# A change to a kernel

A Trainium2 kernel in Tile for eight cores. Each change is traced through the code before it is run; then its result is given, and at the end why.

## The reference

~~~python
import numpy as np
import jax
import jax.numpy as jnp
def _softmax(x, axis=-1):
    return jax.nn.softmax(x, axis=axis)
def _gelu(x):
    return jax.nn.gelu(x, approximate=True)
def _silu(x):
    return jax.nn.silu(x)
def _sigmoid(x):
    return jax.nn.sigmoid(x)
def _layernorm(x, axis=-1, eps=1e-05):
    m = jnp.mean(x, axis=axis, keepdims=True)
    v = jnp.var(x, axis=axis, keepdims=True)
    return (x - m) / jnp.sqrt(v + eps)
def _scatter_add(tgt, idx, src, axis=0):
    return tgt.at[idx].add(src)
def _segment_sum(src, seg, n):
    return jax.ops.segment_sum(src, seg, n)
kernel_name = 'mk_conv_preact_d1_conv_nchw384_r2_1af4f1'
def setup_float32(seed: int=0):
    np.random.seed(seed)
    _w = jnp.asarray
    def _rec_inputs():
        import jax
        import jax.numpy as jnp
        _gk = jax.random.key(0)
        x = -0.0003483 + 1 * jax.random.normal(jax.random.fold_in(_gk, 1), (16, 192, 48, 48), jnp.float32)
        return x
    x = _rec_inputs()
    def _L0_conv_setup():
        import jax, jax.numpy as jnp
        import numpy as np
        EPS = 1e-12
        key = jax.random.key(0)
        k1, k2, k3 = jax.random.split(key, 3)
        b, c, H, W = (16, 192, 48, 48)
        heads = 8
        x = jax.random.normal(k1, (b, c, H, W), dtype=jnp.float32)
        w_qkv = jax.random.normal(k2, (c, 3 * c), dtype=jnp.float32) / np.sqrt(c)
        temperature = jnp.ones((1, heads, 1, 1), dtype=jnp.float32)
        w_out = jax.random.normal(k3, (c, c), dtype=jnp.float32) / np.sqrt(c)
        b_out = jnp.zeros((c,), dtype=jnp.float32)
        return {'x': x, 'w_qkv': w_qkv, 'temperature': temperature, 'w_out': w_out, 'b_out': b_out}
    _L0_conv_all = _L0_conv_setup()
    _L0_conv_in = {k: v for k, v in _L0_conv_all.items() if k in ('w_qkv', 'temperature', 'w_out', 'b_out')}
    del _L0_conv_all
    return {'x': x, 'L0_conv_w_qkv': _L0_conv_in['w_qkv'], 'L0_conv_temperature': _L0_conv_in['temperature'], 'L0_conv_w_out': _L0_conv_in['w_out'], 'L0_conv_b_out': _L0_conv_in['b_out']}
def reference_float32(x, L0_conv_w_qkv, L0_conv_temperature, L0_conv_w_out, L0_conv_b_out):
    import jax
    import jax.numpy as jnp
    def _L0_conv_ref(x, w_qkv, temperature, w_out, b_out):
        import jax, jax.numpy as jnp
        import numpy as np
        EPS = 1e-12
        b, c, H, W = x.shape
        h = temperature.shape[1]
        d = c // h
        n = H * W
        xt = x.reshape(b, c, n).transpose(0, 2, 1)
        qkv = xt @ w_qkv
        q, k, v = jnp.split(qkv, 3, axis=-1)
        q = q.reshape(b, n, h, d).transpose(0, 2, 1, 3)
        k = k.reshape(b, n, h, d).transpose(0, 2, 3, 1)
        v = v.reshape(b, n, h, d).transpose(0, 2, 1, 3)
        q = q / jnp.maximum(jnp.sqrt(jnp.sum(q * q, axis=-2, keepdims=True)), EPS)
        k = k / jnp.maximum(jnp.sqrt(jnp.sum(k * k, axis=-1, keepdims=True)), EPS)
        k = k * temperature
        attn = jnp.einsum('bhpn,bhnq->bhpq', k, q)
        attn = jax.nn.softmax(attn, axis=-1)
        out = jnp.einsum('bhnp,bhpq->bhnq', v, attn)
        out = out.transpose(0, 2, 1, 3).reshape(b, n, c)
        out = out @ w_out + b_out
        out = out.transpose(0, 2, 1).reshape(b, c, H, W)
        return out
    def _gn(v, G=32, eps=1e-05):
        B_, C_, H_, W_ = v.shape
        g = v.reshape(B_, G, C_ // G, H_, W_)
        m = jnp.mean(g, axis=(2, 3, 4), keepdims=True)
        s = jnp.var(g, axis=(2, 3, 4), keepdims=True)
        return ((g - m) / jnp.sqrt(s + eps)).reshape(v.shape)
    def _ln_c(v, eps=1e-06):
        m = jnp.mean(v, axis=1, keepdims=True)
        s = jnp.var(v, axis=1, keepdims=True)
        return (v - m) / jnp.sqrt(s + eps)
    def _ln_t(v, eps=1e-05):
        m = jnp.mean(v, axis=-1, keepdims=True)
        s = jnp.var(v, axis=-1, keepdims=True)
        return (v - m) / jnp.sqrt(s + eps)
    def _to_tokens(v):
        B_, C_, H_, W_ = v.shape
        return v.reshape(B_, C_, H_ * W_).transpose(0, 2, 1)
    def _from_tokens(t, like):
        B_, C_, H_, W_ = like.shape
        return t.transpose(0, 2, 1).reshape(B_, C_, H_, W_)
    x = x + _L0_conv_ref(_gn(x), L0_conv_w_qkv, L0_conv_temperature, L0_conv_w_out, L0_conv_b_out)
    return x
_drawn_inputs = setup_float32
def setup_float32(seed=0):
    import zlib
    import numpy as np
    out = dict(_drawn_inputs(seed))
    spreads = {'L0_conv_temperature': (1.0, 0.2), 'L0_conv_b_out': (0.0, 0.1)}
    factors = {}
    for name, (base, spread) in spreads.items():
        noise = np.random.default_rng([zlib.crc32(name.encode()), seed]).standard_normal(out[name].shape)
        drawn = base * np.exp(spread * noise) if base else spread * noise
        out[name] = jnp.asarray(drawn.astype(out[name].dtype))
    for name, factor in factors.items():
        out[name] = (out[name] * factor).astype(out[name].dtype)
    return out
def setup_inputs():
    return {k: jnp.asarray(v).astype(jnp.bfloat16) for k, v in setup_float32(0).items()}
def reference(**inputs):
    out = reference_float32(**{k: v.astype(jnp.float32) for k, v in inputs.items()})
    return jax.tree.map(lambda v: v.astype(jnp.bfloat16), out)
~~~

## The kernel

This version passes the check below.

~~~python
import numpy as np
import ml_dtypes
from concourse import mybir
from concourse import bass
from concourse.libnrt import (
    PhysicalAddress,
    get_dma_mask_from_physical,
    logical_to_physical_core_id,
)
BF = mybir.dt.bfloat16
F32 = mybir.dt.float32
ALU = mybir.AluOpType
ACTF = mybir.ActivationFunctionType
ENG = mybir.EngineType
AX = mybir.AxisListType
PSUM = bass.MemoryType.PSUM
NB = 2
N = 2304
CH = 96
NBLK = N // 128
CUTS = [0, 256, 768, 1280, 1792, N]
PIECES = len(CUTS) - 1
LSC = 2.0**24
BIG = 2.0**46
ROWK = float(np.sqrt(1.0 / (72.0 * N)))
def input_shard_spec():
    return {"x": (("core_a", "core_b", "hbm"), None, None, None)}
def _senders(arm):
    base = arm.logical - arm.logical % 8
    dst = logical_to_physical_core_id(base, arm.node_id_4)
    masks = {}
    for r in range(1, 8):
        src = logical_to_physical_core_id(base + r, arm.node_id_4)
        masks[r] = get_dma_mask_from_physical(src, dst)
    pa = PhysicalAddress.from_phys(dst, node_id=arm.node_id_4)
    return masks, dict(pid=pa.pnc, routing_id=pa.rid)
def _constants(nc):
    ident = np.eye(CH, dtype=np.float32)
    grp = np.arange(CH) // 6
    same = (grp[:, None] == grp[None, :]).astype(np.float32)
    f32 = np.concatenate([ident, same / (6.0 * N)], axis=1)
    hsel = (np.arange(CH)[None, :] // 24 == np.arange(4)[:, None]).astype(np.float32)
    b16 = np.zeros((CH, 5 * CH), np.float32)
    b16[:, 0:CH] = same
    b16[:, CH : 2 * CH] = same - 12.0 * ident
    b16[0, 2 * CH : 3 * CH] = 1.0
    b16[1:5, 2 * CH : 3 * CH] = hsel
    for t in range(2):
        b16[0, (3 + t) * CH : (4 + t) * CH] = -BIG
        b16[1:5, (3 + t) * CH : (4 + t) * CH] = BIG * hsel
    bf = lambda a: np.ascontiguousarray(a).astype(ml_dtypes.bfloat16)
    return (
        nc.inline_tensor(bf(ident), name="tab_id"),
        nc.inline_tensor(np.ascontiguousarray(f32), name="tab_f32"),
        nc.inline_tensor(bf(b16), name="tab_b16"),
    )
def kernel(tc, ins, outs):
    nc = tc.nc
    x, wqkv, temp = ins["x"], ins["L0_conv_w_qkv"], ins["L0_conv_temperature"]
    wout, bout = ins["L0_conv_w_out"], ins["L0_conv_b_out"]
    xv = x.rearrange("b (t p) h w -> b p t (h w)", t=2)
    ov = outs[0].rearrange("b (t p) h w -> b p t (h w)", t=2)
    tab_i, tab_f, tab_b = _constants(nc)
    with (
        tc.sbuf_pool(name="cst", bufs=1) as cst,
        tc.sbuf_pool(name="big", bufs=1) as big,
        tc.sbuf_pool(name="wk", bufs=2) as wk,
        tc.tile_pool(name="ps", bufs=2, space=PSUM) as ps,
    ):
        recv = []
        for b in range(NB):
            for p in range(PIECES):
                w = CUTS[p + 1] - CUTS[p]
                recv.append([big.tile([CH, 2, w], BF, name=f"recv{b}_{p}_{r}") for r in range(7)])
        flat = [t for row in recv for t in row]
        nc.scalar.preload_act_table_set("natural_log_exp_and_others")
        xs = [big.tile([CH, 2, N], BF, name=f"x{b}") for b in range(NB)]
        for a, e in ((0, 256), (256, 512), (512, 1024), (1024, 1536), (1536, 2048), (2048, N)):
            nc.sync.dma_start(out=xs[0][:, :, a:e], in_=xv[0, :, :, a:e])
        identb = cst.tile([CH, CH], BF, name="identb")
        nc.scalar.dma_start(out=identb[:], in_=tab_i[:])
        tf = cst.tile([CH, 2 * CH], F32, name="tf")
        nc.sync.dma_start(out=tf[:], in_=tab_f[:])
        tb = cst.tile([CH, 5 * CH], BF, name="tb")
        nc.sync.dma_start(out=tb[:], in_=tab_b[:])
        wsb = cst.tile([CH, 2, 576], BF, name="wsb")
        nc.sync.dma_start(out=wsb[:], in_=wqkv.rearrange("(t p) j -> p t j", t=2))
        tmp = cst.tile([CH, 8], BF, name="tmp")
        bo = cst.tile([1, 192], BF, name="bo")
        with nc.allow_non_contiguous_dma(reason="eight values on every partition"):
            nc.gpsimd.dma_start(
                out=tmp[:], in_=temp.rearrange("a h c d -> a (h c d)").to_broadcast([CH, 8])
            )
        nc.gpsimd.dma_start(out=bo[:], in_=bout.rearrange("(a j) -> a j", a=1))
        wo = cst.tile([CH, 2, 192], BF, name="wo")
        nc.sync.dma_start(out=wo[:], in_=wout.rearrange("(t p) j -> p t j", t=2))
        for a, e in ((0, N // 2), (N // 2, N)):
            nc.sync.dma_start(out=xs[1][:, :, a:e], in_=xv[1, :, :, a:e])
        pid = nc.sync.partition_id()
        identf = tf[:, 0:CH]
        bd = tf[:, CH : 2 * CH]
        rowc = tb[:, 0 : 2 * CH].rearrange("p (k c) -> p k c", k=2)
        warm = cst.tile([128, 256], BF, name="warm")
        nc.vector.memset(warm[:], 0.0)
        xts = []
        for b in range(NB):
            xt = big.tile([128, NBLK, 193], BF, name=f"xt{b}")
            nc.vector.memset(xt[:, :, 192:193], 1.0)
            xts.append(xt)
        ones = cst.tile([CH, CH], BF, name="ones")
        nc.gpsimd.memset(ones[:], 1.0)
        epsc = cst.tile([CH, 3], F32, name="epsc")
        nc.gpsimd.memset(epsc[:, 0:1], 1e-5)
        nc.gpsimd.memset(epsc[:, 1:2], float(np.log(2.0) * 12))
        nc.gpsimd.memset(epsc[:, 2:3], 2.0**-63)
        res = [
            [big.tile([CH, 2, CUTS[p + 1] - CUTS[p]], BF, name=f"res{b}_{p}") for p in range(PIECES)]
            for b in range(NB)
        ]
        wvt = cst.tile([CH, 2, 192], BF, name="wvt")
        wkt = cst.tile([CH, 2, 192], BF, name="wkt")
        for i in range(2):
            nc.gpsimd.tensor_tensor(
                wkt[:, i].rearrange("p (h d) -> p h d", h=8),
                wsb[:, i, 192:384].rearrange("p (h d) -> p h d", h=8),
                tmp[:].rearrange("p (h a) -> p h a", a=1).to_broadcast([CH, 8, 24]),
                ALU.mult,
            )
        gt = [None, None]
        def gram_unit(b, k, m, eng):
            xt = xts[b]
            if k == 0:
                gt[b] = ps.tile([CH, 386], F32, name=f"g{b}", tag="g", bufs=2)
            g = gt[b]
            pt = ps.tile([128, 4, 2, CH], BF, name="pt", tag="py", bufs=2)
            def tr():
                for j in range(m):
                    for t in range(2):
                        nc.tensor.transpose(
                            pt[:, j, t, :],
                            xs[b][:, t, (k + j) * 128 : (k + j + 1) * 128],
                            identb[:],
                        )
            def ev():
                dst = xt[:, k : k + m, 0:192]
                src = pt[:, 0:m].rearrange("p m t c -> p m (t c)")
                if eng == "v":
                    nc.vector.tensor_copy(dst, src)
                else:
                    nc.scalar.copy(dst, src)
            def mm():
                for j in range(k, k + m):
                    sp = j == NBLK - 1
                    nc.tensor.matmul(
                        g[:, 0:193], lhsT=xt[:, j, 0:CH], rhs=xt[:, j], start=j == 0, stop=sp,
                        skip_group_check=True,
                    )
                    nc.tensor.matmul(
                        g[:, 289:386], lhsT=xt[:, j, CH:192], rhs=xt[:, j, CH:193],
                        start=False, stop=sp, skip_group_check=True,
                    )
            return tr, ev, mm
        def weights():
            pv = ps.tile([CH, 2, 2, CH], BF, name="pv", tag="t", bufs=2)
            for t in range(2):
                for ct in range(2):
                    nc.tensor.transpose(
                        pv[:, t, ct, :],
                        wsb[:, ct, 384 + CH * t : 384 + CH * (t + 1)],
                        identb[:],
                    )
            nc.scalar.copy(wvt[:].rearrange("p t (c k) -> p t c k", c=2), pv[:])
        def chain(b, fill):
            g = gt[b]
            sb = wk.tile([CH, 2], BF, name="sb")
            st = wk.tile([CH, 2, 2], F32, name="st")
            junk = wk.tile([CH, CH], BF, name="junk")
            raw = wk.tile([CH, CH], F32, name="raw")
            scol = g[:, 192:386].rearrange("p (t c) -> p t c", t=2)[:, :, 0:1]
            scol = bass_cols(g)
            nc.vector.tensor_copy(sb[:], scol)
            nc.scalar.copy(raw[:], g[:, CH:192])
            nc.vector.tensor_copy(st[:, 0, :], scol)
            for t in range(2):
                nc.vector.scalar_tensor_tensor(
                    junk[:], g[:, 289 * t : 289 * t + CH], 1.0, identf, ALU.mult, ALU.mult,
                    accum_out=st[:, 1, t : t + 1],
                )
            rp = ps.tile([1, 2, 2, CH], F32, name="rp", tag="sm", bufs=2)
            for t in range(2):
                nc.tensor.matmul(
                    rp[:, :, t, :], lhsT=sb[:, t : t + 1], rhs=rowc, start=True, stop=True,
                    skip_group_check=True,
                )
            nc.tensor.matmul(
                g[:, 193:289], lhsT=raw[:], rhs=identf, start=False, stop=False,
                skip_group_check=True,
            )
            so = ps.tile([CH, 2, 2], F32, name="so", tag="sm", bufs=2)
            nc.tensor.matmul(so[:], lhsT=bd, rhs=st[:], start=True, stop=True)
            rw = wk.tile([1, 2, 2, CH], BF, name="rw")
            nc.scalar.activation(rw[:], rp[:], ACTF.Copy, scale=ROWK)
            fill("v")
            dv = wk.tile([CH, 2], F32, name="dv")
            mv = wk.tile([CH, 2], F32, name="mv")
            nm = wk.tile([CH, 2], BF, name="nm")
            nc.vector.tensor_scalar(mv[:], so[:, 0, :], -1.0, None, ALU.mult)
            nc.vector.scalar_tensor_tensor(
                dv[:], mv[:], -1.0, mv[:], ALU.mult, ALU.mult
            )
            nc.vector.tensor_tensor(dv[:], dv[:], so[:, 1, :], ALU.add)
            nc.scalar.activation(dv[:], dv[:], ACTF.Ln, bias=epsc[:, 0:1])
            nc.scalar.activation(dv[:], dv[:], ACTF.Exp, scale=-0.5)
            nc.vector.tensor_copy(nm[:], mv[:])
            fill("v")
            for k in range(2):
                ra, rb = rw[:, k], rw[:, 1 - k]
                rbf = rb.rearrange("p t c -> p (t c)")
                nc.tensor.matmul(
                    g[:, 0:192], lhsT=ra[:, 0], rhs=rbf, start=False, stop=False,
                    skip_group_check=True,
                )
                nc.tensor.matmul(
                    g[:, 193:289], lhsT=ra[:, 1], rhs=rb[:, 0], start=False, stop=False,
                    skip_group_check=True,
                )
                nc.tensor.matmul(
                    g[:, 289:385], lhsT=ra[:, 1], rhs=rb[:, 1], start=False, stop=k == 1,
                    skip_group_check=True,
                )
            gs = wk.tile([CH, 2, 192], BF, name="gs")
            nc.vector.tensor_scalar(gs[:, 0], g[:, 0:192], dv[:, 0:1], None, ALU.mult)
            nc.scalar.mul(gs[:, 1], g[:, 193:385], dv[:, 1:2])
            fill("a")
            tq = wk.tile([CH, 2, 192], BF, name="tq")
            pr = wk.tile([CH, 2, 384], BF, name="pr")
            pts = []
            for i in range(2):
                pt = ps.tile([CH, 384], F32, name="ptt", tag="t", bufs=2)
                for j in range(2):
                    nc.tensor.matmul(
                        pt[:], lhsT=gs[:, j, CH * i : CH * (i + 1)], rhs=wsb[:, j, 0:384],
                        start=j == 0, stop=j == 1,
                    )
                pts.append(pt)
            sp = ps.tile([CH, 386], F32, name="sp", tag="sm", bufs=2)
            nc.tensor.matmul(
                sp[:, 0:192], lhsT=tb[0:5, 2 * CH : 3 * CH], rhs=tb[0:5, 3 * CH : 5 * CH],
                start=True, stop=False, skip_group_check=True,
            )
            for i in range(2):
                nc.scalar.mul(tq[:, i], pts[i][:, 0:192], dv[:, i : i + 1])
                nc.vector.scalar_tensor_tensor(
                    pr[:, i], pts[i][:], dv[:, i : i + 1], wsb[:, i, 0:384], ALU.mult, ALU.mult
                )
            fill("a")
            for i in range(2):
                for t in range(2):
                    nc.tensor.matmul(
                        sp[:, CH * t : CH * (t + 1)],
                        lhsT=wkt[:, i, CH * t : CH * (t + 1)],
                        rhs=tq[:, i, CH * t : CH * (t + 1)],
                        start=False, stop=False, skip_group_check=True,
                    )
            for i in range(2):
                nc.tensor.matmul(
                    sp[:, 192:384], lhsT=ones[:], rhs=pr[:, i, 0:192],
                    start=False, stop=False, skip_group_check=True,
                )
                for t in range(2):
                    nc.tensor.matmul(
                        sp[:, 384 + t : 385 + t],
                        lhsT=pr[:, i, 192 + CH * t : 192 + CH * (t + 1)], rhs=ones[:, 0:1],
                        start=False, stop=(i == 1 and t == 1), skip_group_check=True,
                    )
            fill("v")
            nr = wk.tile([CH, 194], F32, name="nr")
            nc.scalar.activation(nr[:], sp[:, 192:386], ACTF.Ln, scale=LSC, bias=epsc[:, 2:3])
            nc.scalar.activation(nr[:], nr[:], ACTF.Exp, scale=-0.5, bias=epsc[:, 1:2])
            rk = wk.tile([CH, 2], F32, name="rk")
            nrk = wk.tile([CH, 2], F32, name="nrk")
            lo = wk.tile([CH, 2, CH], F32, name="lo")
            lj = wk.tile([CH, 2, CH], F32, name="lj")
            ng = wk.tile([CH, 2], F32, name="ng")
            ex = wk.tile([CH, 2, CH], BF, name="ex")
            sm = wk.tile([CH, 2], F32, name="smx")
            aa = wk.tile([CH, 2, CH], BF, name="aa")
            nc.vector.tensor_scalar(nrk[:], nr[:, 192:194], 1e12, -1.0, ALU.min, ALU.mult)
            nc.vector.scalar_tensor_tensor(
                lo[:].rearrange("p t c -> p (t c)"), nr[:, 0:192], 1e12, sp[:, 0:192],
                ALU.min, ALU.mult,
            )
            nc.vector.tensor_scalar(rk[:], nr[:, 192:194], 1e12, None, ALU.min)
            fill("a")
            for t in range(2):
                nc.vector.tensor_scalar(
                    lj[:, t], lo[:, t], nrk[:, t : t + 1], None, ALU.mult, ALU.min,
                    accum_out=ng[:, t : t + 1],
                )
                nc.scalar.activation(
                    ex[:, t], lo[:, t], ACTF.Exp, scale=rk[:, t : t + 1],
                    bias=ng[:, t : t + 1], accum_out=sm[:, t : t + 1],
                )
            for t in range(2):
                nc.vector.reciprocal(sm[:, t : t + 1], sm[:, t : t + 1])
                nc.vector.tensor_scalar(aa[:, t], ex[:, t], sm[:, t : t + 1], None, ALU.mult)
            fill("v")
            cp = ps.tile([CH, 2, 192], F32, name="cp", tag="sm", bufs=2)
            for t in range(2):
                nc.tensor.matmul(
                    cp[:, t], lhsT=aa[:, t], rhs=wvt[:, t], start=True, stop=True,
                    skip_group_check=True,
                )
            ct = wk.tile([CH, 2, 192], BF, name="ct")
            nc.scalar.copy(ct[:, 0], cp[:, 0])
            nc.vector.tensor_copy(ct[:, 1], cp[:, 1])
            fill("a")
            ms = wk.tile([CH, 2, 192], BF, name="ms")
            mp = ps.tile([CH, 2, 192], F32, name="mp", tag="t", bufs=2)
            for i in range(2):
                for t in range(2):
                    nc.tensor.matmul(
                        mp[:, i], lhsT=ct[:, t, CH * i : CH * (i + 1)], rhs=wo[:, t],
                        start=t == 0, stop=t == 1, skip_group_check=True,
                    )
            nc.vector.tensor_scalar(ms[:, 0], mp[:, 0], dv[:, 0:1], None, ALU.mult)
            nc.scalar.mul(ms[:, 1], mp[:, 1], dv[:, 1:2])
            fill("v")
            bp = ps.tile([CH, 2], F32, name="bp", tag="sm", bufs=2)
            for t in range(2):
                nc.tensor.matmul(
                    bp[:, t : t + 1], lhsT=bo[:, CH * t : CH * (t + 1)], rhs=ones[0:1, 0:1],
                    start=True, stop=False, skip_group_check=True,
                )
                for i in range(2):
                    nc.tensor.matmul(
                        bp[:, t : t + 1], lhsT=ms[:, i, CH * t : CH * (t + 1)],
                        rhs=nm[:, i : i + 1], start=False, stop=i == 1, skip_group_check=True,
                    )
            bias = wk.tile([CH, 2], F32, name="bias")
            nc.vector.tensor_copy(bias[:], bp[:])
            outp[b] = (ms, bias)
        def bass_cols(g):
            return g[:, 192:386:193]
        outp = [None, None]
        def apply(b, p):
            ms, bias = outp[b]
            rt = res[b][p]
            lo, hi = CUTS[p], CUTS[p + 1]
            w = hi - lo
            ys = []
            for t in range(2):
                y = ps.tile([CH, 512], F32, name="y", tag="py", bufs=2)
                for i in range(2):
                    nc.tensor.matmul(
                        y[:, 0:w], lhsT=ms[:, i, CH * t : CH * (t + 1)], rhs=xs[b][:, i, lo:hi],
                        start=i == 0, stop=(i == 1 and t == 0),
                    )
                if t:
                    nc.tensor.matmul(
                        y[:, 0:w], lhsT=identb[:], rhs=xs[b][:, t, lo:hi], start=False, stop=True,
                    )
                ys.append(y)
            nc.vector.scalar_tensor_tensor(
                rt[:, 0], ys[0][:, 0:w], bias[:, 0:1], xs[b][:, 0, lo:hi], ALU.add, ALU.add
            )
            nc.scalar.activation(rt[:, 1], ys[1][:, 0:w], ACTF.Identity, bias=bias[:, 1:2])
        def send(cc, b, p):
            s = b * PIECES + p
            for arm in tc.SwitchCoreId([ENG.Pool], n=256):
                masks, to = _senders(arm)
                r = arm.logical % 8
                if r:
                    far = masks[r] != 0xFFFF
                    cc.remote_dma(
                        recv[s][r - 1][:], res[b][p][:], remote_sem=cc.sems[2 * s + far],
                        dma_engine_mask=masks[r], **to,
                    )
                else:
                    if s == 0:
                        cc.wait_entry_barrier(synchronizes=[])
                    for far in range(2):
                        rs = [q for q in masks if (masks[q] != 0xFFFF) == bool(far)]
                        cc.wait_inc(
                            cc.sems[2 * s + far],
                            sum(bin(masks[q]).count("1") for q in rs),
                            acquire=[recv[s][q - 1][:] for q in rs],
                        )
        def store(b, p, rs):
            s = b * PIECES + p
            lo, hi = CUTS[p], CUTS[p + 1]
            for r in rs:
                src = recv[s][r - 1] if r else res[b][p]
                nc.sync.dma_start(out=ov[2 * r + b, :, :, lo:hi], in_=src[:], cond=(pid == 0))
        with tc.collective(
            replica_groups=[list(range(8))], shared_outs=[t[:] for t in flat],
            sems=2 * NB * PIECES,
        ) as cc:
            with tc.manual_schedule(engines={ENG.PE, ENG.DVE, ENG.Activation}):
                wp = ps.tile([128, 256], F32, name="wp", tag="t", bufs=2)
                for _ in range(8):
                    nc.tensor.matmul(wp[:], lhsT=warm[:, 0:128], rhs=warm[:], start=True, stop=True)
                k, prev = 0, None
                for m in (2, 2, 4, 4, 4, 2):
                    tr, ev, mm = gram_unit(0, k, m, "v")
                    tr()
                    ev()
                    if prev:
                        prev()
                    prev = mm
                    k += m
                prev()
                weights()
                units = [gram_unit(1, 2 * u, 2, "v") for u in range(0)]
                state = dict(u=0, prev=None)
                def fill0(eng):
                    if state["prev"]:
                        state["prev"]()
                        state["prev"] = None
                    if state["u"] < NBLK // 2:
                        tr, ev, mm = gram_unit(1, 2 * state["u"], 2, eng)
                        tr()
                        ev()
                        state["prev"] = mm
                        state["u"] += 1
                chain(0, fill0)
                todo = list(range(PIECES))
                def piece(b):
                    p = todo.pop(0)
                    apply(b, p)
                    send(cc, b, p)
                    store(b, p, range(8))
                piece(0)
                piece(0)
                while state["prev"] or state["u"] < NBLK // 2:
                    fill0("a")
                cnt = [0]
                def fill1(eng):
                    cnt[0] += 1
                    if todo and cnt[0] % 2 == 0:
                        piece(0)
                chain(1, fill1)
                while todo:
                    piece(0)
                todo = list(range(PIECES))
                while todo:
                    piece(1)
~~~

## The check

Each version is built for the chip and then run in the instruction-level simulator with its race detector on. The run must end, and the outputs must be finite and agree with the reference within bounds. A version can fail by a data race, a semaphore race, a deadlock, NaN or inf, wrong values, a read of memory that it has not written, or a refusal by the build. The simulator fills memory that was never written with NaN and refuses most reads of bytes that still belong to an earlier tile. Tile gives a tile its slot at its first write; tiles of one tag take their slots in the order in which the code first writes them, while other ready work may be reordered; a deadlock over slots is found when the kernel is built. The race detector takes semaphore waits and drains, with what follows from them, as order. Queue order serves between TensorE's matmuls and transposes, except in the row-tile case below; on another engine it does not order a compute instruction's write after an earlier compute instruction's read, whatever the distance. It also counts as data races, when nothing orders them, two engines on one PSUM bank and 32-partition quadrant, reads included; two matmuls from different row tiles of one tiling mode into one bank and quadrant; and two Pool instructions in which different Q7 cores both read or both write the same 16 partitions, the cores being counted from each operand's start partition. A wait on an engine's compute instruction covers its earlier compute instructions. Most reads of SBUF or PSUM bytes last written under another tensor's name are refused, padding included.

## Change 1, to the kernel above

~~~diff
--- before.py
+++ after.py
@@ -20,6 +20,7 @@
 NBLK = N // 128
 CUTS = [0, 256, 768, 1280, 1792, N]
 PIECES = len(CUTS) - 1
+GROUPS = ((1, 2, 3), (4, 5, 6, 7))
 LSC = 2.0**24
 BIG = 2.0**46
 ROWK = float(np.sqrt(1.0 / (72.0 * N)))
@@ -59,7 +60,7 @@
     x, wqkv, temp = ins["x"], ins["L0_conv_w_qkv"], ins["L0_conv_temperature"]
     wout, bout = ins["L0_conv_w_out"], ins["L0_conv_b_out"]
     xv = x.rearrange("b (t p) h w -> b p t (h w)", t=2)
-    ov = outs[0].rearrange("b (t p) h w -> b p t (h w)", t=2)
+    ov = outs[0].rearrange("(r b) (t p) h w -> b p r t (h w)", b=NB, t=2)
     tab_i, tab_f, tab_b = _constants(nc)
     with (
         tc.sbuf_pool(name="cst", bufs=1) as cst,
@@ -71,7 +72,7 @@
         for b in range(NB):
             for p in range(PIECES):
                 w = CUTS[p + 1] - CUTS[p]
-                recv.append([big.tile([CH, 2, w], BF, name=f"recv{b}_{p}_{r}") for r in range(7)])
+                recv.append([big.tile([CH, len(g), 2, w], BF, name=f"recv{b}_{p}_{g[0]}") for g in GROUPS])
         flat = [t for row in recv for t in row]
         nc.scalar.preload_act_table_set("natural_log_exp_and_others")
         xs = [big.tile([CH, 2, N], BF, name=f"x{b}") for b in range(NB)]
@@ -126,158 +127,174 @@
                 tmp[:].rearrange("p (h a) -> p h a", a=1).to_broadcast([CH, 8, 24]),
                 ALU.mult,
             )
-        gt = [None, None]
-        def gram_unit(b, k, m, eng):
-            xt = xts[b]
-            if k == 0:
-                gt[b] = ps.tile([CH, 386], F32, name=f"g{b}", tag="g", bufs=2)
-            g = gt[b]
-            pt = ps.tile([128, 4, 2, CH], BF, name="pt", tag="py", bufs=2)
-            def tr():
-                for j in range(m):
+        ga, gb = [None, None], [None, None]
+        class Unit:
+            def __init__(self, b, k, m):
+                self.b, self.k, self.m = b, k, m
+            def tr(self):
+                self.pt = ps.tile([128, 2, 2, CH], BF, name="pt", tag="py", bufs=2)
+                for j in range(self.m):
                     for t in range(2):
                         nc.tensor.transpose(
-                            pt[:, j, t, :],
-                            xs[b][:, t, (k + j) * 128 : (k + j + 1) * 128],
+                            self.pt[:, j, t, :],
+                            xs[self.b][:, t, (self.k + j) * 128 : (self.k + j + 1) * 128],
                             identb[:],
                         )
-            def ev():
-                dst = xt[:, k : k + m, 0:192]
-                src = pt[:, 0:m].rearrange("p m t c -> p m (t c)")
+            def ev(self, eng):
+                dst = xts[self.b][:, self.k : self.k + self.m, 0:192]
+                src = self.pt[:, 0 : self.m].rearrange("p m t c -> p m (t c)")
                 if eng == "v":
                     nc.vector.tensor_copy(dst, src)
                 else:
                     nc.scalar.copy(dst, src)
-            def mm():
-                for j in range(k, k + m):
+            def mm(self):
+                b, xt = self.b, xts[self.b]
+                if self.k == 0:
+                    ga[b] = ps.tile([CH, 193], F32, name="ga", tag="ga", bufs=1)
+                    gb[b] = ps.tile([CH, 193], F32, name="gb", tag="gb", bufs=1)
+                for j in range(self.k, self.k + self.m):
                     sp = j == NBLK - 1
                     nc.tensor.matmul(
-                        g[:, 0:193], lhsT=xt[:, j, 0:CH], rhs=xt[:, j], start=j == 0, stop=sp,
+                        ga[b][:], lhsT=xt[:, j, 0:CH], rhs=xt[:, j], start=j == 0, stop=sp,
                         skip_group_check=True,
                     )
                     nc.tensor.matmul(
-                        g[:, 289:386], lhsT=xt[:, j, CH:192], rhs=xt[:, j, CH:193],
-                        start=False, stop=sp, skip_group_check=True,
-                    )
-            return tr, ev, mm
-        def weights():
-            pv = ps.tile([CH, 2, 2, CH], BF, name="pv", tag="t", bufs=2)
+                        gb[b][:, CH:193], lhsT=xt[:, j, CH:192], rhs=xt[:, j, CH:193],
+                        start=j == 0, stop=sp, skip_group_check=True,
+                    )
+        units = [[Unit(b, 2 * u, 2) for u in range(NBLK // 2)] for b in range(NB)]
+        def dummy(k, w=128):
+            for _ in range(k):
+                nc.tensor.matmul(
+                    wp[:, 0:w], lhsT=warm[:, 0:128], rhs=warm[:, 0:w], start=True, stop=True
+                )
+        def pv_tr():
+            pv[0] = ps.tile([CH, 2, 2, CH], BF, name="pv", tag="py", bufs=2)
             for t in range(2):
                 for ct in range(2):
                     nc.tensor.transpose(
-                        pv[:, t, ct, :],
+                        pv[0][:, t, ct, :],
                         wsb[:, ct, 384 + CH * t : 384 + CH * (t + 1)],
                         identb[:],
                     )
-            nc.scalar.copy(wvt[:].rearrange("p t (c k) -> p t c k", c=2), pv[:])
-        def chain(b, fill):
-            g = gt[b]
+        def pv_ev():
+            nc.vector.tensor_copy(wvt[:].rearrange("p t (c k) -> p t c k", c=2), pv[0][:])
+        pv = [None]
+        def chain(b, at):
+            a, bb = ga[b], gb[b]
             sb = wk.tile([CH, 2], BF, name="sb")
             st = wk.tile([CH, 2, 2], F32, name="st")
             junk = wk.tile([CH, CH], BF, name="junk")
             raw = wk.tile([CH, CH], F32, name="raw")
-            scol = g[:, 192:386].rearrange("p (t c) -> p t c", t=2)[:, :, 0:1]
-            scol = bass_cols(g)
-            nc.vector.tensor_copy(sb[:], scol)
-            nc.scalar.copy(raw[:], g[:, CH:192])
-            nc.vector.tensor_copy(st[:, 0, :], scol)
-            for t in range(2):
-                nc.vector.scalar_tensor_tensor(
-                    junk[:], g[:, 289 * t : 289 * t + CH], 1.0, identf, ALU.mult, ALU.mult,
-                    accum_out=st[:, 1, t : t + 1],
-                )
+            nc.scalar.copy(raw[:], a[:, CH:192])
+            nc.scalar.copy(sb[:, 0:1], a[:, 192:193])
+            nc.vector.tensor_copy(st[:, 0, 1:2], bb[:, 192:193])
+            nc.vector.scalar_tensor_tensor(
+                junk[:], bb[:, CH:192], 1.0, identf, ALU.mult, ALU.mult, accum_out=st[:, 1, 1:2]
+            )
+            nc.scalar.copy(sb[:, 1:2], bb[:, 192:193])
+            nc.vector.tensor_copy(st[:, 0, 0:1], a[:, 192:193])
+            nc.vector.scalar_tensor_tensor(
+                junk[:], a[:, 0:CH], 1.0, identf, ALU.mult, ALU.mult, accum_out=st[:, 1, 0:1]
+            )
+            at("stats")
+            nc.tensor.matmul(
+                bb[:, 0:CH], lhsT=raw[:], rhs=identf, start=False, stop=False,
+                skip_group_check=True,
+            )
             rp = ps.tile([1, 2, 2, CH], F32, name="rp", tag="sm", bufs=2)
             for t in range(2):
                 nc.tensor.matmul(
                     rp[:, :, t, :], lhsT=sb[:, t : t + 1], rhs=rowc, start=True, stop=True,
                     skip_group_check=True,
                 )
-            nc.tensor.matmul(
-                g[:, 193:289], lhsT=raw[:], rhs=identf, start=False, stop=False,
-                skip_group_check=True,
-            )
             so = ps.tile([CH, 2, 2], F32, name="so", tag="sm", bufs=2)
             nc.tensor.matmul(so[:], lhsT=bd, rhs=st[:], start=True, stop=True)
             rw = wk.tile([1, 2, 2, CH], BF, name="rw")
             nc.scalar.activation(rw[:], rp[:], ACTF.Copy, scale=ROWK)
-            fill("v")
+            at("so")
             dv = wk.tile([CH, 2], F32, name="dv")
-            mv = wk.tile([CH, 2], F32, name="mv")
+            mq = wk.tile([CH, 2], F32, name="mq")
             nm = wk.tile([CH, 2], BF, name="nm")
-            nc.vector.tensor_scalar(mv[:], so[:, 0, :], -1.0, None, ALU.mult)
-            nc.vector.scalar_tensor_tensor(
-                dv[:], mv[:], -1.0, mv[:], ALU.mult, ALU.mult
-            )
-            nc.vector.tensor_tensor(dv[:], dv[:], so[:, 1, :], ALU.add)
-            nc.scalar.activation(dv[:], dv[:], ACTF.Ln, bias=epsc[:, 0:1])
+            for t in range(2):
+                nc.vector.tensor_scalar(
+                    mq[:, t : t + 1], so[:, 0, t : t + 1], so[:, 0, t : t + 1],
+                    so[:, 1, t : t + 1], ALU.mult, ALU.subtract,
+                )
+            nc.vector.tensor_scalar(nm[:], so[:, 0, :], -1.0, None, ALU.mult)
+            nc.scalar.activation(dv[:], mq[:], ACTF.Ln, scale=-1.0, bias=epsc[:, 0:1])
             nc.scalar.activation(dv[:], dv[:], ACTF.Exp, scale=-0.5)
-            nc.vector.tensor_copy(nm[:], mv[:])
-            fill("v")
+            at("var")
             for k in range(2):
                 ra, rb = rw[:, k], rw[:, 1 - k]
-                rbf = rb.rearrange("p t c -> p (t c)")
-                nc.tensor.matmul(
-                    g[:, 0:192], lhsT=ra[:, 0], rhs=rbf, start=False, stop=False,
-                    skip_group_check=True,
-                )
-                nc.tensor.matmul(
-                    g[:, 193:289], lhsT=ra[:, 1], rhs=rb[:, 0], start=False, stop=False,
-                    skip_group_check=True,
-                )
-                nc.tensor.matmul(
-                    g[:, 289:385], lhsT=ra[:, 1], rhs=rb[:, 1], start=False, stop=k == 1,
-                    skip_group_check=True,
+                nc.tensor.matmul(
+                    a[:, 0:192], lhsT=ra[:, 0], rhs=rb.rearrange("p t c -> p (t c)"),
+                    start=False, stop=k == 1, skip_group_check=True,
+                )
+                nc.tensor.matmul(
+                    bb[:, 0:192], lhsT=ra[:, 1], rhs=rb.rearrange("p t c -> p (t c)"),
+                    start=False, stop=k == 1, skip_group_check=True,
                 )
             gs = wk.tile([CH, 2, 192], BF, name="gs")
-            nc.vector.tensor_scalar(gs[:, 0], g[:, 0:192], dv[:, 0:1], None, ALU.mult)
-            nc.scalar.mul(gs[:, 1], g[:, 193:385], dv[:, 1:2])
-            fill("a")
-            tq = wk.tile([CH, 2, 192], BF, name="tq")
-            pr = wk.tile([CH, 2, 384], BF, name="pr")
-            pts = []
-            for i in range(2):
-                pt = ps.tile([CH, 384], F32, name="ptt", tag="t", bufs=2)
-                for j in range(2):
-                    nc.tensor.matmul(
-                        pt[:], lhsT=gs[:, j, CH * i : CH * (i + 1)], rhs=wsb[:, j, 0:384],
-                        start=j == 0, stop=j == 1,
-                    )
-                pts.append(pt)
+            nc.vector.tensor_scalar(gs[:, 0], a[:, 0:192], dv[:, 0:1], None, ALU.mult)
+            nc.scalar.mul(gs[:, 1], bb[:, 0:192], dv[:, 1:2])
+            dw = wk.tile([CH, 2, 384], BF, name="dw")
+            dk = wk.tile([CH, 2, 192], BF, name="dk")
+            for i in (1, 0):
+                nc.vector.tensor_scalar(
+                    dw[:, i], wsb[:, i, 0:384], dv[:, i : i + 1], None, ALU.mult
+                )
+                nc.scalar.mul(dk[:, i], wkt[:, i], dv[:, i : i + 1])
+            at("gs")
+            tk = ps.tile([CH, 2, 192], F32, name="tk", tag="t", bufs=2)
+            tp = ps.tile([CH, 2, 192], F32, name="tp", tag="t", bufs=2)
+            for dst, c in ((tk, 192), (tp, 0)):
+                for i in range(2):
+                    for j in range(2):
+                        nc.tensor.matmul(
+                            dst[:, i], lhsT=gs[:, j, CH * i : CH * (i + 1)],
+                            rhs=wsb[:, j, c : c + 192], start=j == 0, stop=j == 1,
+                            skip_group_check=True,
+                        )
             sp = ps.tile([CH, 386], F32, name="sp", tag="sm", bufs=2)
             nc.tensor.matmul(
                 sp[:, 0:192], lhsT=tb[0:5, 2 * CH : 3 * CH], rhs=tb[0:5, 3 * CH : 5 * CH],
                 start=True, stop=False, skip_group_check=True,
             )
-            for i in range(2):
-                nc.scalar.mul(tq[:, i], pts[i][:, 0:192], dv[:, i : i + 1])
-                nc.vector.scalar_tensor_tensor(
-                    pr[:, i], pts[i][:], dv[:, i : i + 1], wsb[:, i, 0:384], ALU.mult, ALU.mult
-                )
-            fill("a")
+            at("T")
+            tq = wk.tile([CH, 2, 192], BF, name="tq")
+            prk = wk.tile([CH, 2, 192], BF, name="prk")
+            prq = wk.tile([CH, 2, 192], BF, name="prq")
+            for i in range(2):
+                nc.vector.tensor_tensor(prk[:, i], tk[:, i], dw[:, i, 192:384], ALU.mult)
+            for i in range(2):
+                nc.scalar.copy(tq[:, i], tp[:, i])
+                nc.vector.tensor_tensor(prq[:, i], tq[:, i], dw[:, i, 0:192], ALU.mult)
+            at("pr")
             for i in range(2):
                 for t in range(2):
                     nc.tensor.matmul(
+                        sp[:, 384 + t : 385 + t],
+                        lhsT=prk[:, i, CH * t : CH * (t + 1)], rhs=ones[:, 0:1],
+                        start=False, stop=False, skip_group_check=True,
+                    )
+            for i in range(2):
+                for t in range(2):
+                    nc.tensor.matmul(
                         sp[:, CH * t : CH * (t + 1)],
-                        lhsT=wkt[:, i, CH * t : CH * (t + 1)],
+                        lhsT=dk[:, i, CH * t : CH * (t + 1)],
                         rhs=tq[:, i, CH * t : CH * (t + 1)],
                         start=False, stop=False, skip_group_check=True,
                     )
             for i in range(2):
                 nc.tensor.matmul(
-                    sp[:, 192:384], lhsT=ones[:], rhs=pr[:, i, 0:192],
-                    start=False, stop=False, skip_group_check=True,
-                )
-                for t in range(2):
-                    nc.tensor.matmul(
-                        sp[:, 384 + t : 385 + t],
-                        lhsT=pr[:, i, 192 + CH * t : 192 + CH * (t + 1)], rhs=ones[:, 0:1],
-                        start=False, stop=(i == 1 and t == 1), skip_group_check=True,
-                    )
-            fill("v")
+                    sp[:, 192:384], lhsT=ones[:], rhs=prq[:, i],
+                    start=False, stop=i == 1, skip_group_check=True,
+                )
+            at("norm")
             nr = wk.tile([CH, 194], F32, name="nr")
             nc.scalar.activation(nr[:], sp[:, 192:386], ACTF.Ln, scale=LSC, bias=epsc[:, 2:3])
             nc.scalar.activation(nr[:], nr[:], ACTF.Exp, scale=-0.5, bias=epsc[:, 1:2])
-            rk = wk.tile([CH, 2], F32, name="rk")
             nrk = wk.tile([CH, 2], F32, name="nrk")
             lo = wk.tile([CH, 2, CH], F32, name="lo")
             lj = wk.tile([CH, 2, CH], F32, name="lj")
@@ -285,26 +302,26 @@
             ex = wk.tile([CH, 2, CH], BF, name="ex")
             sm = wk.tile([CH, 2], F32, name="smx")
             aa = wk.tile([CH, 2, CH], BF, name="aa")
-            nc.vector.tensor_scalar(nrk[:], nr[:, 192:194], 1e12, -1.0, ALU.min, ALU.mult)
+            at("rn")
             nc.vector.scalar_tensor_tensor(
                 lo[:].rearrange("p t c -> p (t c)"), nr[:, 0:192], 1e12, sp[:, 0:192],
                 ALU.min, ALU.mult,
             )
-            nc.vector.tensor_scalar(rk[:], nr[:, 192:194], 1e12, None, ALU.min)
-            fill("a")
+            nc.vector.tensor_scalar(nrk[:], nr[:, 192:194], 1e12, -1.0, ALU.min, ALU.mult)
             for t in range(2):
                 nc.vector.tensor_scalar(
                     lj[:, t], lo[:, t], nrk[:, t : t + 1], None, ALU.mult, ALU.min,
                     accum_out=ng[:, t : t + 1],
                 )
                 nc.scalar.activation(
-                    ex[:, t], lo[:, t], ACTF.Exp, scale=rk[:, t : t + 1],
+                    ex[:, t], lj[:, t], ACTF.Exp, scale=-1.0,
                     bias=ng[:, t : t + 1], accum_out=sm[:, t : t + 1],
                 )
+            at("exp")
             for t in range(2):
                 nc.vector.reciprocal(sm[:, t : t + 1], sm[:, t : t + 1])
                 nc.vector.tensor_scalar(aa[:, t], ex[:, t], sm[:, t : t + 1], None, ALU.mult)
-            fill("v")
+            at("aa")
             cp = ps.tile([CH, 2, 192], F32, name="cp", tag="sm", bufs=2)
             for t in range(2):
                 nc.tensor.matmul(
@@ -312,27 +329,28 @@
                     skip_group_check=True,
                 )
             ct = wk.tile([CH, 2, 192], BF, name="ct")
-            nc.scalar.copy(ct[:, 0], cp[:, 0])
-            nc.vector.tensor_copy(ct[:, 1], cp[:, 1])
-            fill("a")
+            for t in range(2):
+                nc.scalar.copy(ct[:, t], cp[:, t])
+            at("ct")
             ms = wk.tile([CH, 2, 192], BF, name="ms")
-            mp = ps.tile([CH, 2, 192], F32, name="mp", tag="t", bufs=2)
+            mps = [ps.tile([CH, 192], F32, name="mp", tag="t", bufs=2) for _ in range(2)]
+            for t in range(2):
+                for i in range(2):
+                    nc.tensor.matmul(
+                        mps[i][:], lhsT=ct[:, t, CH * i : CH * (i + 1)], rhs=wo[:, t],
+                        start=t == 0, stop=t == 1, skip_group_check=True,
+                    )
+            at("mp")
+            nc.vector.tensor_scalar(ms[:, 0], mps[0][:], dv[:, 0:1], None, ALU.mult)
+            nc.scalar.mul(ms[:, 1], mps[1][:], dv[:, 1:2])
+            bp = ps.tile([CH, 2], F32, name="bp", tag="sm", bufs=2)
+            for t in range(2):
+                nc.tensor.matmul(
+                    bp[:, t : t + 1], lhsT=bo[:, CH * t : CH * (t + 1)], rhs=ones[0:1, 0:1],
+                    start=t == 0, stop=False, skip_group_check=True,
+                )
             for i in range(2):
                 for t in range(2):
-                    nc.tensor.matmul(
-                        mp[:, i], lhsT=ct[:, t, CH * i : CH * (i + 1)], rhs=wo[:, t],
-                        start=t == 0, stop=t == 1, skip_group_check=True,
-                    )
-            nc.vector.tensor_scalar(ms[:, 0], mp[:, 0], dv[:, 0:1], None, ALU.mult)
-            nc.scalar.mul(ms[:, 1], mp[:, 1], dv[:, 1:2])
-            fill("v")
-            bp = ps.tile([CH, 2], F32, name="bp", tag="sm", bufs=2)
-            for t in range(2):
-                nc.tensor.matmul(
-                    bp[:, t : t + 1], lhsT=bo[:, CH * t : CH * (t + 1)], rhs=ones[0:1, 0:1],
-                    start=True, stop=False, skip_group_check=True,
-                )
-                for i in range(2):
                     nc.tensor.matmul(
                         bp[:, t : t + 1], lhsT=ms[:, i, CH * t : CH * (t + 1)],
                         rhs=nm[:, i : i + 1], start=False, stop=i == 1, skip_group_check=True,
@@ -340,8 +358,6 @@
             bias = wk.tile([CH, 2], F32, name="bias")
             nc.vector.tensor_copy(bias[:], bp[:])
             outp[b] = (ms, bias)
-        def bass_cols(g):
-            return g[:, 192:386:193]
         outp = [None, None]
         def apply(b, p):
             ms, bias = outp[b]
@@ -365,83 +381,89 @@
                 rt[:, 0], ys[0][:, 0:w], bias[:, 0:1], xs[b][:, 0, lo:hi], ALU.add, ALU.add
             )
             nc.scalar.activation(rt[:, 1], ys[1][:, 0:w], ACTF.Identity, bias=bias[:, 1:2])
-        def send(cc, b, p):
+        def send(b, p):
             s = b * PIECES + p
             for arm in tc.SwitchCoreId([ENG.Pool], n=256):
                 masks, to = _senders(arm)
                 r = arm.logical % 8
                 if r:
-                    far = masks[r] != 0xFFFF
+                    g = int(r in GROUPS[1])
                     cc.remote_dma(
-                        recv[s][r - 1][:], res[b][p][:], remote_sem=cc.sems[2 * s + far],
-                        dma_engine_mask=masks[r], **to,
-                    )
-                else:
-                    if s == 0:
-                        cc.wait_entry_barrier(synchronizes=[])
-                    for far in range(2):
-                        rs = [q for q in masks if (masks[q] != 0xFFFF) == bool(far)]
-                        cc.wait_inc(
-                            cc.sems[2 * s + far],
-                            sum(bin(masks[q]).count("1") for q in rs),
-                            acquire=[recv[s][q - 1][:] for q in rs],
-                        )
-        def store(b, p, rs):
+                        recv[s][g][:, r - GROUPS[g][0]], res[b][p][:],
+                        remote_sem=cc.sems[2 * s + g], dma_engine_mask=masks[r], **to,
+                    )
+                elif s == 0:
+                    cc.wait_entry_barrier(synchronizes=[])
+        def collect(b, p, g):
             s = b * PIECES + p
+            for arm in tc.SwitchCoreId([ENG.Pool], n=256):
+                masks, to = _senders(arm)
+                if arm.logical % 8 == 0:
+                    cc.wait_inc(
+                        cc.sems[2 * s + g], sum(bin(masks[q]).count("1") for q in GROUPS[g]),
+                        acquire=[recv[s][g][:]],
+                    )
             lo, hi = CUTS[p], CUTS[p + 1]
-            for r in rs:
-                src = recv[s][r - 1] if r else res[b][p]
-                nc.sync.dma_start(out=ov[2 * r + b, :, :, lo:hi], in_=src[:], cond=(pid == 0))
+            for t in range(2):
+                nc.sync.dma_start(
+                    out=ov[b][:, GROUPS[g][0] : GROUPS[g][-1] + 1, t, lo:hi],
+                    in_=recv[s][g][:, :, t, :], cond=(pid == 0),
+                )
+        def own(b, p):
+            lo, hi = CUTS[p], CUTS[p + 1]
+            nc.sync.dma_start(out=ov[b][:, 0, :, lo:hi], in_=res[b][p][:], cond=(pid == 0))
+        def piece(b, p):
+            apply(b, p)
+            send(b, p)
+        U = units[1]
+        hooks0 = {
+            "stats": lambda: (U[0].tr(), dummy(2)),
+            "so": lambda: (U[1].tr(), dummy(4), U[0].ev("a")),
+            "var": lambda: U[1].ev("v"),
+            "gs": lambda: (dummy(6), U[2].tr()),
+            "T": lambda: (U[0].mm(),),
+            "pr": lambda: U[2].ev("a"),
+            "norm": lambda: (U[1].mm(), U[3].tr(), U[2].mm(), U[4].tr(), U[3].ev("v")),
+            "rn": lambda: (U[4].ev("a"), U[3].mm(), pv_tr(), pv_ev()),
+            "exp": lambda: (U[5].tr(), U[4].mm(), U[6].tr(), U[5].ev("v"), U[5].mm()),
+            "aa": lambda: U[6].ev("v"),
+            "ct": lambda: (U[7].tr(), U[6].mm(), U[7].ev("v"), U[8].tr(), U[8].ev("a")),
+            "mp": lambda: U[7].mm(),
+        }
+        hooks1 = {
+            "stats": lambda: piece(0, 2),
+            "var": lambda: None,
+            "T": lambda: piece(0, 3),
+            "rn": lambda: piece(0, 4),
+        }
         with tc.collective(
             replica_groups=[list(range(8))], shared_outs=[t[:] for t in flat],
             sems=2 * NB * PIECES,
         ) as cc:
-            with tc.manual_schedule(engines={ENG.PE, ENG.DVE, ENG.Activation}):
+            with tc.manual_schedule(engines={ENG.PE, ENG.DVE, ENG.Activation, ENG.Pool, ENG.SP}):
                 wp = ps.tile([128, 256], F32, name="wp", tag="t", bufs=2)
-                for _ in range(8):
-                    nc.tensor.matmul(wp[:], lhsT=warm[:, 0:128], rhs=warm[:], start=True, stop=True)
-                k, prev = 0, None
-                for m in (2, 2, 4, 4, 4, 2):
-                    tr, ev, mm = gram_unit(0, k, m, "v")
-                    tr()
-                    ev()
+                dummy(10, 256)
+                prev = None
+                for u in units[0]:
+                    u.tr()
+                    u.ev("v")
                     if prev:
-                        prev()
-                    prev = mm
-                    k += m
-                prev()
-                weights()
-                units = [gram_unit(1, 2 * u, 2, "v") for u in range(0)]
-                state = dict(u=0, prev=None)
-                def fill0(eng):
-                    if state["prev"]:
-                        state["prev"]()
-                        state["prev"] = None
-                    if state["u"] < NBLK // 2:
-                        tr, ev, mm = gram_unit(1, 2 * state["u"], 2, eng)
-                        tr()
-                        ev()
-                        state["prev"] = mm
-                        state["u"] += 1
-                chain(0, fill0)
-                todo = list(range(PIECES))
-                def piece(b):
-                    p = todo.pop(0)
-                    apply(b, p)
-                    send(cc, b, p)
-                    store(b, p, range(8))
-                piece(0)
-                piece(0)
-                while state["prev"] or state["u"] < NBLK // 2:
-                    fill0("a")
-                cnt = [0]
-                def fill1(eng):
-                    cnt[0] += 1
-                    if todo and cnt[0] % 2 == 0:
-                        piece(0)
-                chain(1, fill1)
-                while todo:
-                    piece(0)
-                todo = list(range(PIECES))
-                while todo:
-                    piece(1)
+                        prev.mm()
+                    prev = u
+                prev.mm()
+                chain(0, lambda k: hooks0.get(k, lambda: None)())
+                piece(0, 0)
+                piece(0, 1)
+                U[8].mm()
+                chain(1, lambda k: hooks1.get(k, lambda: None)())
+                for p in range(PIECES):
+                    piece(1, p)
+                for b, seq in (
+                    (0, "O0 O1 N0 O2 N1 O3 F0 N2 O4 N3 F1 N4 F2 F3 F4"),
+                    (1, "O0 N0 O1 N1 F0 O2 N2 F1 O3 N3 F2 O4 N4 F3 F4"),
+                ):
+                    for k, p in ((e[0], int(e[1])) for e in seq.split()):
+                        if k == "O":
+                            own(b, p)
+                        else:
+                            collect(b, p, int(k == "F"))
~~~

### Trace

1. The hunks in order.
   - `GROUPS` is new: senders 1–3 and 4–7.
   - `ov` becomes a `b p r t (h w)` view.
   - `recv` becomes two tiles per piece, `[96, 3, 2, w]` and `[96, 4, 2, w]`.
   - The `g` tag (2 slots) becomes `ga` and `gb` (1 slot each). `Unit` allocates `pt` inside `tr`, and `pv` moves from tag `t` to `py`.
   - `chain` gets separate Gram banks, `mq`, `dw`, `dk`, `tk`/`tp`, `prk`/`prq`. `Exp` now reads `lj`. There are two `mp` tiles and a single start in `bp`.
   - `send` is split into `send`, `collect` and `own`. Semaphore `2*s + far` becomes `2*s + g`.
   - `manual_schedule` adds Pool and SP. Hooks replace the fill counters.

2. PSUM banks. Tags are `ga` 1, `gb` 1, `py` 2, `t` 2, `sm` 2, which is 8 banks of 2 KiB. The largest tiles: `pt` 2·2·96·2 = 768 B, `tk` 384·4 = 1536 B, `sp` 386·4 = 1544 B, `y` 2048 B. All fit.

3. SBUF is near the limit, so it is added in bytes per partition.
   - `big`: recv 7·2·2304·2·2 = 129024, xs 18432, xts 13896, res 18432; total 179784.
   - `cst`: 192+768+960+2304+16+384+768+512+192+12+768+768 = 7644.
   - `wk`, one buffer: sb 4, st 16, junk 192, raw 384, rw 768, dv 8, mq 8, nm 4, gs 768, dw 1536, dk 768, tq/prk/prq 2304, nr 776, nrk 8, lo 768, lj 768, ng 8, ex 384, smx 8, aa 384, ct 768, ms 768, bias 8 = 11408; two buffers 22816.
   - Sum 210244. Rounding small tiles up to 32 B adds about 572, giving 210816. Against 208 KiB = 212992, about 2.1 KiB is left. It fits, though the Trainium skill gives that limit only approximately.

4. Single-buffered Gram banks. `U[0].mm()` writes `ga[1]` and `gb[1]` at hook "T". The last readers of `ga[0]`/`gb[0]` are the two `gs` instructions, written before "gs". PE waits for those, and neither waits for anything later. No cycle.

5. Written bits in `gb`. `gb[b][:, CH:193]` at j = 0 has `start=True`, which by the Trainium skill's PSUM page clears the bits of the whole bank on the three quadrants. Columns 0:96 are then clear when `bb[:, 0:CH]` gets `raw.T` with `start=False`, so the first write overwrites. The rank-one updates `bb[:, 0:192]` then accumulate G10 and G11 together. Nothing stale is read: before that point only columns 96:193 of `bb` are read.

6. `py` rotation in hooks0. U0.tr, U1.tr; U0.ev, U1.ev; U2.tr, U2.ev; U3.tr, U4.tr; U3.ev, U4.ev; pv_tr (slot of U3), pv_ev; U5.tr, U6.tr (slot of pv); U5.ev, U6.ev; U7.tr, U7.ev, U8.tr, U8.ev. Each third tile comes after the evacuation of the one two earlier. Every `mm` follows its `ev`, and the order is 0 (T), 1–2 (norm), 3 (rn), 4–5 (exp), 6 (ct), 7 (mp), then 8 before `chain(1)`. Start falls at j = 0 and stop at j = 17. `wvt` is written at "rn", before `cp` reads it. Closed.

7. Tag `t`. `wp` takes one slot and its last `dummy` is at "gs", before `tk` and `tp`. `tp` takes the slot `wp` leaves. The `mps` pair follows the reads of `tk` and `tp`. Tag `sm`: rp, so, sp, cp, bp; each next-but-one tile comes after the earlier tile's reads (`rw`; `mq` and `nm`; `lo`). No slot cycle.

8. Is the variance right? `mq` = mean·mean − meansq = −var; `Ln(scale=-1.0, bias=eps)` gives ln(var+eps), and Exp with −0.5 the reciprocal root. The operands are a PSUM column with two PSUM pointer scalars. The skill says pointer scalars do not count toward the one PSUM tensor input, and both are F32. Legal.

9. Where `dv` moved. Old: `tq = dv·pt`, `sp += wkt.T tq`. New: `dk = dv·wkt`, `tq = tp`; same product. `prq = tq·(dv·w_q)` and `prk = tk·(dv·w_k)` equal the old `pr`, apart from bf16 rounding of `dw` and `tq`, which is a relative error near 2^-8. Norms are sums over 192 rows, so this should average out.

10. `sp` groups. The mask matmul starts and clears the bank. Columns 384 and 385 are first written with clear bits, then added to at i = 1. Columns 192:384 do the same, with the last carrying `stop`. In `bp`, only t = 0 starts; column 1's first write finds a clear bit, and the later i loop adds to both columns. With the old per-column start the interleaved order would have lost column 0; the changed flag avoids that.

11. Softmax from `lj`. `lj = lo·nrk`, and `ng` is its minimum, so −lj + ng = lo·rk − max(lo·rk). Was `lj` formerly unread? Yes. Its elementwise value is `op0` alone, as the scalar for `op1` is `None` and `min` serves the accumulator. A masked lane has lo near −2^46·nr, lj large and positive, and Exp gives 0. No infinity: 2^46 times at most ordinary reciprocal norms stays far inside fp32. The denominator is at least about 1.

12. Bank conflicts between engines. `tk` is read only by DVE and `tp` only by ACT, in separate banks. `mps[0]` is DVE, `mps[1]` ACT. `a` and `bb` are read by both engines, and each bank is one tile, so the same-bank pairs get semaphores. `cp` is read by ACT only. `wp` shares no bank while live.

13. Semaphores. A sender with r = 5 picks g = 1, index r − 4 = 1, semaphore `2*s+1`. Core 0 waits on the same one for the sum of the mask popcounts over `GROUPS[g]`, the full total of exactly those senders, so no partial set can meet it. s runs 0..9, giving 20 semaphores, matching `sems=2*NB*PIECES`. Mixing mask widths on one semaphore does no harm when the total is waited for. Each semaphore has one wait.

14. Does splitting `send` from `collect` leave a store unprotected? `collect` puts `wait_inc(... acquire=[recv[s][g][:]])` before the stores that read `recv[s][g]`, and the acquire covers the whole tile. `own` reads `res`, written by DVE and ACT. The entry-barrier wait is still first on core 0's Pool, at s = 0.

15. Order on Pool and SP. On core 0 Pool runs barrier, then 20 waits; on others ten sends. SP runs O0 O1 N0 …; a store may wait behind a receive, but receives need only remote sends, which wait on remote compute, not on core 0's SP. `recv` and `res` slots are never reused, so compute does not wait on stores. No cycle. The sequences hold O, N, F for 0–4 each.

16. Output indices. `(r b)` gives batch 2r + b, as before. The N store writes r = 1..3 from three recv slots, F r = 4..7. Both sides have shape `[96, 3 or 4, w]` with a contiguous last dim, and partitions are from dim 0. All 16 images are covered once.

17. Work across chains. `ms` and `bias` have two buffers; `piece(0, 2..4)` runs in hooks1 before the second `ms` matters, and `hooks1` names existing hook points, so all five pieces of b = 0 are done.

18. Nothing failing was found. The riskiest new access is the merged `recv` read, closed by `acquire=[recv[s][g][:]]` with the full popcount. Remaining doubt lies in the SBUF margin and in how the builder takes slices of a shared tile inside the core switch. The forecast is a pass.

Verdict before the run: it passes the check (chance of passing: 80 in 100).

### Result

The version passed the check.

## Why change 1 passed

A near version gave wrong values:

~~~text
AssertionError: relative error 6.391585e-02 > 2e-2
assert 0.06391585160172093 < 0.02
~~~

From that version to this one:

~~~diff
--- before.py
+++ after.py
@@ -348,5 +348,5 @@
                 nc.tensor.matmul(
                     bp[:, t : t + 1], lhsT=bo[:, CH * t : CH * (t + 1)], rhs=ones[0:1, 0:1],
-                    start=True, stop=False, skip_group_check=True,
+                    start=t == 0, stop=False, skip_group_check=True,
                 )
             for i in range(2):
~~~

The place most easily broken is the `bp` bank. The new order issues both `bo` matmuls first, then both `ms` products with `i` outside `t`, so columns 0 and 1 are open together in one bank. The Trainium skill's PSUM page gives the rule: a matmul with the start flag clears the written-bits of the whole bank on its quadrants, without changing the data, and a later matmul without it overwrites where the bit is clear.

With `start=True` for both `t`, the second `bo` matmul clears column 0's bit. The first `ms` matmul into column 0 then overwrites, and `bo` drops out of `bias[:, 0:1]`, the bias of channels 0–95. Column 1 keeps its term. The near version failed with `0.06391585160172093 < 0.02`. `b_out` is drawn with spread 0.1, so losing it on half of the channels gives about that size, and the only line that differs is this flag.

`start=t == 0` keeps it right: one clear, then column 1's first write finds a clear bit and overwrites, and all later matmuls add. The earlier kernel could use `start=True` per column because it finished column 0, both `ms` products included, before starting column 1. The chip follows the same rule.

The trace in hindsight. Step 10 decided it: it named the interleaved `bp` order and the changed flag. Its "would have lost column 0" is too strong: only the `bo` term in column 0 is lost, and the two `ms` products remain.

Step 15 is false in "On core 0 Pool runs barrier, then 20 waits". `cc.wait_inc` by default executes nothing and holds no engine; later accesses to the buffers in `acquire=` wait, here the SP stores that read `recv`. The absence of a cycle still holds.

The SBUF sum in step 3 recounts to 210244, or 210816 padded, and the build accepted it. Step 9's rounding stays within the bounds. Step 18's doubt about slices of a shared `recv` tile in the core switch is settled for build and simulator.

To carry over. When matmuls into several columns of one PSUM bank are reordered so that their groups are open together, check that only the first matmul issued in that bank and quadrants carries the start flag.
